# A change to a kernel

A Trainium2 kernel in raw Bass. Each change is traced through the code before it is run; then its result is given, and at the end why.

## The inputs

From the reference program:

~~~python
kernel_name = 'mk_conv_seq_d2_conv_nhwc512_r4_1bac5c'
~~~

The reference program's inputs, by name, type and shape:

~~~text
x: float32 [4, 16, 16, 128]
L0_conv_ln_g: float32 [128]
L0_conv_ln_b: float32 [128]
L0_conv_wq: float32 [128, 128]
L0_conv_bq: float32 [128]
L0_conv_wv: float32 [128, 128]
L0_conv_bv: float32 [128]
L0_conv_dw_w: float32 [128, 1, 7, 7]
L0_conv_dw_b: float32 [128]
L0_conv_pw_w: float32 [2, 128, 1, 1]
L0_conv_mq_w: float32 [128, 128]
L0_conv_mq_b: float32 [128]
L0_conv_mk_w: float32 [128, 128]
L0_conv_mk_b: float32 [128]
L0_conv_mv_w: float32 [128, 128]
L0_conv_mv_b: float32 [128]
L0_conv_mo_w: float32 [128, 128]
L0_conv_mo_b: float32 [128]
L0_conv_mlp_w: float32 [128, 128]
L0_conv_mlp_b: float32 [128]
L1_conv_gn_gamma: float32 [128]
L1_conv_gn_beta: float32 [128]
L1_conv_wq: float32 [128, 128]
L1_conv_bq: float32 [128]
L1_conv_wk: float32 [128, 128]
L1_conv_bk: float32 [128]
L1_conv_wv: float32 [128, 128]
L1_conv_bv: float32 [128]
L1_conv_wo: float32 [128, 128]
L1_conv_bo: float32 [128]
~~~

## The kernel

This version passes the check below. Parts that the changes do not touch are left out, as marked.

~~~python
from contextlib import ExitStack
import concourse.bass as bass
from concourse import mybir
from concourse.alu_op_type import AluOpType as ALU
F32 = mybir.dt.float32
BF16 = mybir.dt.bfloat16
ACT = mybir.ActivationFunctionType
AX = mybir.AxisListType
P = 128
B, H, W, C = 4, 16, 16, 128
HW = H * W
S = HW // P
T = B * S
NH = 8
HD = C // NH
G = 2
PAIRS = NH // 2
KS, R = 7, 2
OH, OW = H // R, W // R
PIX = OH * OW
VW = 2 * HD + 2
LN_EPS, GN_EPS = 1e-5, 1e-6
GROUP = C // 32
PHASES = R * R
BLK = C // PHASES
N_WARM = 8
def kernel_row(shift, phase):
    k = R * shift + phase + KS // 2
    return k if 0 <= k < KS else None
def reach(shift, n):
    return max(0, -shift), min(n, n - shift)
SHIFT_1D = range(-2, 2)
SHIFTS = sorted(((sy, sx) for sy in SHIFT_1D for sx in SHIFT_1D), key=lambda s: s != (0, 0))
WD_CHUNK = 4
PACKS = {
# ... lines 36 to 42 left out
ROWS = ["bq_conv", "ln_b", "mo_b", "bo1"]
def columns(parts):
    at, out = 0, {}
    for name, n in parts:
        out[name] = (at, at + n)
        at += n
    return out, at
PLACE = {pack: columns(parts) for pack, parts in PACKS.items()}
def build(nc, x, early, fold, mid, late, rows, ln_rows, out):
    ctx = ExitStack()
    with ctx:
        def sb(name, shape, dt=F32):
            return ctx.enter_context(nc.sbuf_tensor(name, shape, dt))
        def sem(name):
            return ctx.enter_context(nc.semaphore(name))
        bank0 = ctx.enter_context(nc.psum_tensor("bank0", [P, 512], F32))
        score = ctx.enter_context(nc.psum_tensor("score", [P, PAIRS, 512], F32))
        bank = [bank0] + [score[:, j] for j in range(PAIRS)] + [ctx.enter_context(nc.psum_tensor(f"bank{i}", [P, 512], F32)) for i in range(5, 8)]
# ... lines 61 to 65 left out
        ones_row = sb("ones_row", [1, P])
# ... lines 67 to 71 left out
        def w(name):
            for n, (at, _) in PLACE.items():
                if name in at:
                    return packs[n][:, at[name][0]:at[name][1]]
            raise KeyError(name)
        def r(name):
            i = ROWS.index(name)
            return row[:, i * C:(i + 1) * C]
# ... lines 80 to 91 left out
        w_vo = sb("w_vo", [P, C])
# ... lines 93 to 100 left out
        out_bias = sb("out_bias", [P, C])
# ... lines 102 to 127 left out
        zmv = sb("zmv", [P, T, 2])
        zve = sb("zve", [P, T])
        zrs = sb("zrs", [P, T])
        z_shift = sb("z_shift", [P, T])
        z_hat = sb("z_hat", [P, T, C])
# ... lines 133 to 151 left out
        stages = {
# ... lines 153 to 155 left out
            "folded weights": """colsum_mm colsum_ok qbias_mm qbias_ok foldq_mm m_q_ok cols_ok foldkv_mm m_kv_ok
                fold1_mm w_vo_ok cols1_ok outbias_mm outbias_ok msabias_mm msabias_ok mlpcol_ok mlpw_ok gamma_ok""",
            "convolution": """q_mm q_out wd_ok move_a move_v qph_a qph_v conv_mm gelu_ok""",
            "sampling": "coord_mm tanh_ok dx_ok dy_ok fx_ok ay_ok hx_ok hy_ok bilin_ok interp_mm sampled_ok",
            "queries, keys, values": "qh_mm qh_ok k_mm k_ok kblk_ok kblk_p v_mm v_even v_odd",
            "attention": """s_mm smax_ok ssub_ok pt_mm exp_ok av_mm recip_ok att_ok attt_mm attt_ok msa_mm xres_ok z_ok""",
            "norm of z and MLP": "zst_ok zmv_ok zve_ok zrs_ok zshift_ok zhat_ok zt_mm zt_ok mlp_mm gel_ok x1t_ok x1rows_mm x1res_ok",
            "group norm": "gst_ok gmv_ok dev_mm dev2_ok gvar_mm gve_ok gmean_ok grs_ok xgn_ok",
            "second attention": """qk_mm q1_ok k1_ok v1_mm v1_ok s1_mm nmax1_ok p1_ok p1t0_mm p1t1_mm p1t0_ok p1t1_ok
                av1_mm rec1_ok y_ok y_out""",
        }
        s = {n: sem(n) for group in stages.values() for n in group.split()}
        block = ctx.enter_context(nc.Block())
# ... lines 169 to 171 left out
        def halves(h):
            return slice(4 * h, 4 * h + 4)
        def conv_views(n, g, k):
            sy, sx = SHIFTS[n]
            y0, y1 = reach(sy, OH)
            x0, x1_ = reach(sx, OW)
            src = q_ph[:, g, k].rearrange("p (yb x) -> p yb x", x=OW)[:, G * (y0 + sy):G * (y1 + sy), x0 + sx:x1_ + sx]
            dst = bank[5][k * BLK:(k + 1) * BLK, 0:G * PIX].rearrange("p (yb x) -> p yb x", x=OW)[:, G * y0:G * y1, x0:x1_]
            return src, dst
        GN_SETS = [range(0, 2), range(2, 4)]
        def tile_bank(i):
            return bank[5 + i % 3]
        ATT_T, MSA = slice(HW, HW + P), slice(HW + P, HW + 2 * P)
        def value_half(copy, eng, e, g, done):
            h = slice(e * PIX, (e + 1) * PIX)
            eng.wait_ge(s["v_mm"], g + 1)
            eng.wait_ge(s["vones_set"], 1)
            if g == 1:
                eng.wait_ge(s["k_ok"], 1)
            copy(v_blk[h, 2 * g:2 * g + 2, :, e * HD:(e + 1) * HD].rearrange("p b j d -> p (b j) d"),
                 bank[0][h, 0:G * PAIRS * HD].rearrange("p (n d) -> p n d", d=HD)).then_inc(done, 1)
        def query_image(b):
            at = HW if b == 1 else 0
            return bank[max(b - 1, 0)][:, at:at + HW]
        def probs_out(copy, eng, b, t):
            eng.wait_ge(s[f"p1t{t}_mm"], b + 1)
            if b >= 2:
                eng.wait_ge(s["av1_mm"], 2 * (b - 2) + t + 1)
            copy(p1_t[:, b % 2, t].rearrange("p j q -> p (j q)"), bank[(2, 0)[t]][:, 0:HW]).then_inc(s[f"p1t{t}_ok"], 1)
        def av_bank(b, t):
            return bank[{(2, 1): 1, (3, 0): 3, (3, 1): 4}.get((b, t), 7)]
        def gn_bank(n):
            return bank[(1, 7)[n]]
        def zt_bank(b):
            return bank[2 if b % 2 == 0 else 7]
        @block.sync
        def _(sp):
            for b in range(G):
                sp.dma_start(x_hw[:, S * b:S * b + S, :], x_hw_dram[:, b]).then_inc(s[f"x_in{b}"], 16)
            sp.dma_start(packs["early"][:, :], early).then_inc(s["early_in"], 16)
            sp.dma_start(row[:, :], rows).then_inc(s["rows_in"], 16)
            sp.dma_start(x_hw[:, halves(1), :].rearrange("p (b s) c -> p b s c", s=S), x_hw_dram[:, G:B]).then_inc(s["x_in2"], 16)
            sp.dma_start(packs["fold"][:, :], fold).then_inc(s["fold_in"], 16)
            sp.dma_start(gb[:, :], ln_rows.partition_broadcast(P)).then_inc(s["lnrow_in"], 16)
            sp.dma_start(packs["mid"][:, :], mid).then_inc(s["mid_in"], 16)
            sp.dma_start(x_st[:, :, :], x_st_dram).then_inc(s["xst_in"], 16)
            sp.dma_start(packs["late"][:, :], late).then_inc(s["late_in"], 16)
            for b in range(B - 1):
                sp.wait_ge(s["y_ok"], 2 * b + 2)
                sp.dma_start(out_dram[:, b, :], y[:, 2 * b:2 * b + 2, :].rearrange("p s c -> p (s c)")).then_inc(s["y_out"], 16)
            for i in (T - 2, T - 1):
                sp.wait_ge(s["y_ok"], i + 1)
                t = i % S
                sp.dma_start(out_dram[:, B - 1, t * C:(t + 1) * C], y[:, i, :]).then_inc(s["y_out"], 16)
            sp.wait_ge(s["y_out"], 16 * (B + 1))
        @block.gpsimd
        def _(pool):
            pool.memset(warm[:, :], 0.0).then_inc(s["warm_set"], 1)
            pool.memset(ones_row[:, :], 1.0)
            pool.memset(ones_col[:, :], 1.0).then_inc(s["ones_set"], 1)
            pool.memset(eps[:, :], LN_EPS)
            pool.memset(neg_half[:, :], -0.5).then_inc(s["consts"], 1)
            pool.memset(v1[:, :, :, C:C + 1], 1.0).then_inc(s["v1ones_set"], 1)
            pool.memset(v_blk[:, :, :, 0:2 * HD], 0.0)
            pool.wait_ge(s["early_in"], 16)
            pool.wait_ge(s["hat_ok"], 4)
            for n in range(0, len(SHIFTS), WD_CHUNK):
                taps = w("dw_q")[:, n * PHASES:(n + WD_CHUNK) * PHASES]
                pool.tensor_tensor(wd[:, n:n + WD_CHUNK].rearrange("p n k j -> p (n k) j"),
                                   w("ident32").unsqueeze(1).to_broadcast([P, WD_CHUNK * PHASES, BLK]),
                                   taps.unsqueeze(2).to_broadcast([P, WD_CHUNK * PHASES, BLK]), ALU.mult).then_inc(s["wd_ok"], 1)
            def norm_affine(h):
                t = halves(h)
                pool.wait_ge(s["hat_a" if h else "hat_ok"], 4)
                pool.wait_ge(s["lnrow_in"], 16)
                pool.tensor_tensor(x_g[:, t], x_hat[:, t], gb[:, 0:C].unsqueeze(1).to_broadcast([P, 4, C]), ALU.mult).then_inc(s["xg_ok"], 1)
                pool.wait_ge(s["xg_ok"], h + 1)
                pool.tensor_tensor(x_ln[:, t], x_g[:, t], gb[:, C:2 * C].unsqueeze(1).to_broadcast([P, 4, C]), ALU.add).then_inc(s["xln_ok"], 1)
            norm_affine(0)
            pool.wait_ge(s["mid_in"], 16)
            pool.tensor_copy(v_blk[:, :, :, 2 * HD:VW],
                             w("ones_mask").unsqueeze(1).unsqueeze(1).to_broadcast([P, B, PAIRS, 2])).then_inc(s["vones_set"], 1)
            norm_affine(1)
            pool.wait_ge(s["bilin_ok"], G)
            pool.wait_ge(s["msabias_ok"], 1)
            pool.wait_ge(s["xst_in"], 16)
            pool.tensor_tensor(x_res[:, :, :], x_st[:, :, :].rearrange("p b (s c) -> p (b s) c", s=S),
                               msa_bias[:, :].unsqueeze(1).to_broadcast([P, T, C]), ALU.add).then_inc(s["xres_ok"], 1)
            pool.wait_ge(s["k_ok"], 1)
            pool.tensor_tensor(k_blk[:, :, G:B].rearrange("p e b q -> p e (b q)"), k_t[:, G:B].rearrange("p b q -> p (b q)").unsqueeze(1).to_broadcast([P, 2, G * PIX]),
                               w("head_of").unsqueeze(2).to_broadcast([P, 2, G * PIX]), ALU.mult).then_inc(s["kblk_p"], 1)
            pool.wait_ge(s["late_in"], 16)
            pool.tensor_scalar(mlp_wg[:, :], w("mlp_w"), w("ln_g"), None, ALU.mult).then_inc(s["mlpw_ok"], 1)
            def z_scale(b):
                pool.wait_ge(s["zve_ok"], b + 1)
                pool.tensor_tensor(zrs[:, 2 * b:2 * b + 2], zve[:, 2 * b:2 * b + 2], neg_half[:, 0:2], ALU.pow).then_inc(s["zrs_ok"], 1)
            def gn_pow(n):
                i = slice(GN_SETS[n].start, GN_SETS[n].stop)
                pool.wait_ge(s["gve_ok"], n + 1)
                pool.tensor_tensor(grs[:, i], gve[:, i], neg_half[:, i], ALU.pow).then_inc(s["grs_ok"], 1)
            z_scale(0)
            pool.tensor_scalar(wq1g[:, :], w("wq1"), w("gn_gamma"), None, ALU.mult)
            pool.tensor_scalar(wk1g[:, :], w("wk1"), w("gn_gamma"), None, ALU.mult)
            z_scale(1)
            z_scale(2)
            pool.wait_ge(s["w_vo_ok"], 1)
            pool.tensor_scalar(w_vog[:, :], w_vo[:, :], w("gn_gamma"), None, ALU.mult).then_inc(s["gamma_ok"], 1)
            z_scale(3)
            gn_pow(0)
            gn_pow(1)
        @block.scalar
        def _(act):
# ... lines 284 to 296 left out
            def phases_out(g):
                act.wait_ge(s["move_a"], g + 1)
                act.copy(q_ph[:, g, 0:2].rearrange("p k n -> p (k n)"), bank[3][:, 0:2 * G * PIX]).then_inc(s["qph_a"], 1)
            def gelu_half(g):
                act.wait_ge(s["conv_mm"], g + 1)
                act.activation(o_act[:, 2 * g:2 * g + 2].rearrange("c b y x -> c y b x"),
                               bank[5][:, 0:G * PIX].rearrange("c (y b x) -> c y b x", b=G, x=OW), ACT.Gelu, bias=w("dw_b")).then_inc(s["gelu_ok"], 1)
            def tanh_half(g):
                act.wait_ge(s["coord_mm"], g + 1)
                act.activation(tanh[:, g].rearrange("p d q -> p (d q)"), bank[(1, 0)[g]][:, 0:2 * G * PIX], ACT.Tanh).then_inc(s["tanh_ok"], 1)
            def hats_half(g):
                act.wait_ge(s["dy_ok"], g + 1)
                act.activation(abs_y[:, g], dist_y[:, g].rearrange("p s q -> p (s q)"), ACT.Abs).then_inc(s["ay_ok"], 1)
                act.wait_ge(s["ay_ok"], g + 1)
                act.activation(hat_y[:, g].rearrange("p s q -> p (s q)"), abs_y[:, g], ACT.Relu, scale=-1.0, bias=1.0).then_inc(s["hy_ok"], 1)
# ... lines 312 to 331 left out
            act.wait_ge(s["msabias_mm"], 1)
            act.copy(msa_bias[:, :], bank[6][:, 0:C]).then_inc(s["msabias_ok"], 1)
            act.activation(mlp_col[:, :], bank[6][:, C:C + 1], ACT.Identity, bias=w("mlp_b")).then_inc(s["mlpcol_ok"], 1)
            hats_half(1)
            def fold_out():
                act.wait_ge(s["fold1_mm"], 1)
                act.copy(w_vo[:, :], bank[0][:, 0:C]).then_inc(s["w_vo_ok"], 1)
                for j, name in enumerate(("bq1", "bk1")):
                    act.activation(cols1[:, j:j + 1], bank[0][:, C + j:C + j + 1], ACT.Identity, bias=w(name)).then_inc(s["cols1_ok"], 1)
            def query_out():
                act.wait_ge(s["qh_mm"], 2)
                act.activation(qh[:, 512:1024], bank[7][:, :], ACT.Identity, bias=cols[:, 0:1]).then_inc(s["qh_ok"], 1)
            def key_out():
                act.wait_ge(s["v_mm"], 2)
                act.activation(k_t[:, G:B, :].rearrange("c b q -> c (b q)"), bank[0][:, G * PIX:2 * G * PIX], ACT.Identity,
                               bias=cols[:, 1:2]).then_inc(s["k_ok"], 1)
            def exp_tile(i):
                act.wait_ge(s["pt_mm"], i + 1)
                if i >= 2:
                    act.wait_ge(s["av_mm"], i - 1)
                act.activation(p_t[:, i % 2].rearrange("p j q -> p (j q)"), tile_bank(i)[:, :], ACT.Exp).then_inc(s["exp_ok"], 1)
            def att_tile(i):
                act.wait_ge(s["attt_mm"], i + 1)
                if i >= 2:
                    act.wait_ge(s["msa_mm"], i - 1)
                act.copy(att_t[:, i % 2], tile_bank(i)[:, ATT_T]).then_inc(s["attt_ok"], 1)
            def zhat_image(b):
                act.wait_ge(s["zshift_ok"], b + 1)
                for i in (2 * b, 2 * b + 1):
                    act.activation(z_hat[:, i], z[:, i], ACT.Identity, scale=zrs[:, i:i + 1], bias=z_shift[:, i:i + 1]).then_inc(s["zhat_ok"], 1)
            def zt_image(b):
                act.wait_ge(s["zt_mm"], b + 1)
                act.copy(z_t[:, 2 * b:2 * b + 2, :].rearrange("c s q -> c (s q)"), zt_bank(b)[:, 0:HW]).then_inc(s["zt_ok"], 1)
            def gelu_image(b):
                act.wait_ge(s["mlp_mm"], b + 1)
                act.activation(gel_t[:, b], bank[3 + b][:, 0:HW], ACT.Gelu, bias=mlp_col[:, :]).then_inc(s["gel_ok"], 1)
            exp_tile(0)
            query_out()
            exp_tile(1)
            exp_tile(2)
            att_tile(0)
            key_out()
            value_half(act.copy, act, 1, 1, s["v_odd"])
            exp_tile(3)
# ... lines 376 to 383 left out
            exp_tile(7)
            att_tile(5)
            act.activation(scratch[:, 3:4], eps[:, :], ACT.Gelu)
            zhat_image(1)
            zt_image(0)
            att_tile(6)
            act.wait_ge(s["mlpcol_ok"], 1)
            gelu_image(0)
            zt_image(1)
            att_tile(7)
            gelu_image(1)
            fold_out()
            zhat_image(2)
            act.wait_ge(s["outbias_mm"], 1)
            act.copy(out_bias[:, :], bank[0][:, 0:C]).then_inc(s["outbias_ok"], 1)
            zt_image(2)
            gelu_image(2)
            zt_image(3)
            gelu_image(3)
            def value_copy(b):
                act.wait_ge(s["v1_mm"], b + 1)
                act.copy(v1[:, b, :, 0:C], bank[1][:, 0:HW].rearrange("p (s c) -> p s c", s=S)).then_inc(s["v1_ok"], 1)
            def exp_image(b):
                act.wait_ge(s["nmax1_ok"], b + 1)
                if b >= 2:
                    act.wait_ge(s["p1t1_mm"], b - 1)
                for t in range(S):
                    act.activation(p1[:, b % 2, t], bank[5 + b % 2][:, t * HW:(t + 1) * HW], ACT.Exp,
                                   bias=nmax1[:, 2 * b + t:2 * b + t + 1]).then_inc(s["p1_ok"], 1)
            def probs_image(b, tiles=range(S)):
                for t in tiles:
                    probs_out(act.copy, act, b, t)
# ... lines 416 to 428 left out
        def _(dve):
            def project_images(g):
                dve.wait_ge(s["qbias_ok"], 1)
                for b in range(G * g, G * g + G):
                    dve.wait_ge(s["q_mm"], max(b + 1, 2))
                    dve.scalar_tensor_tensor(
                        out=q_conv[:, g].rearrange("c (n b x) -> c n b x", b=G, x=R * OW)[:, :, b % G], in0=query_image(b).rearrange("c (n x) -> c n x", x=R * OW), scalar=w("ln_g"),
                        in1=q_bias[:, :].rearrange("c (n x) -> c n x", x=R * OW),
                        op0=ALU.mult, op1=ALU.add).then_inc(s["q_out"], 1)
# ... lines 438 to 459 left out
            def phases_out(g):
                dve.wait_ge(s["move_v"], g + 1)
                dve.tensor_copy(q_ph[:, g, 2:4].rearrange("p k n -> p (k n)"), bank[4][:, 0:2 * G * PIX]).then_inc(s["qph_v"], 1)
# ... lines 463 to 467 left out
            def rows_apart(g):
                dve.wait_ge(s["tanh_ok"], g + 1)
                dve.wait_ge(s["mid_in"], 16)
                dve.scalar_tensor_tensor(out=dist_y[:, g], in0=tanh[:, g, 1].unsqueeze(1).to_broadcast([P, S, G * PIX]), scalar=scale,
                                         in1=gy, op0=ALU.mult, op1=ALU.add).then_inc(s["dy_ok"], 1)
            def sample_weights(g):
                dve.scalar_tensor_tensor(out=dist_x[:, g], in0=tanh[:, g, 0], scalar=scale,
                                         in1=gx, op0=ALU.mult, op1=ALU.add).then_inc(s["dx_ok"], 1)
                dve.wait_ge(s["dx_ok"], g + 1)
                dve.tensor_scalar(falling_x[:, g], dist_x[:, g], -1.0, 1.0, ALU.mult, ALU.add).then_inc(s["fx_ok"], 1)
                dve.wait_ge(s["fx_ok"], g + 1)
                dve.scalar_tensor_tensor(out=hat_x[:, g], in0=dist_x[:, g], scalar=1.0,
                                         in1=falling_x[:, g], op0=ALU.add, op1=ALU.min).then_inc(s["hx_ok"], 1)
            def bilinear(g):
                dve.wait_ge(s["hx_ok"], g + 1)
                dve.wait_ge(s["hy_ok"], g + 1)
                dve.scalar_tensor_tensor(out=bilin[:, g], in0=hat_x[:, g].unsqueeze(1).to_broadcast([P, S, G * PIX]), scalar=0.0,
                                         in1=hat_y[:, g], op0=ALU.max, op1=ALU.mult).then_inc(s["bilin_ok"], 1)
            def sample_out(g):
                dve.wait_ge(s["interp_mm"], g + 1)
                dve.tensor_copy(sampled[:, 2 * g:2 * g + 2, :].rearrange("p b t -> p (b t)"), bank[0][:, 0:G * PIX]).then_inc(s["sampled_ok"], 1)
# ... lines 489 to 498 left out
            value_half(dve.tensor_copy, dve, 0, 0, s["v_even"])
            scores = score[:, :, 0:2 * PIX].rearrange("p j (e q) -> p j e q", q=PIX)
            def max_tile(i):
                dve.wait_ge(s["s_mm"], PAIRS * (i + 1))
                dve.tensor_reduce(smax[:, i % 2].rearrange("p (j e) -> p j e", e=2), scores, AX.X, ALU.max).then_inc(s["smax_ok"], 1)
            def shift_tile(i):
                dve.wait_ge(s["smax_ok"], i + 1)
                if i >= 2:
                    dve.wait_ge(s["pt_mm"], i - 1)
                dve.tensor_tensor(s_sub[:, i % 2].rearrange("p (j e) q -> p j e q", e=2), scores,
                                  smax[:, i % 2].rearrange("p (j e) -> p j e", e=2).unsqueeze(3).to_broadcast([P, PAIRS, 2, PIX]),
                                  ALU.subtract).then_inc(s["ssub_ok"], 1)
            def av(i):
                return tile_bank(i)[:, 0:PAIRS * VW].rearrange("p (j d) -> p j d", d=VW)
            def recip_tile(i):
                dve.wait_ge(s["av_mm"], i + 1)
                dve.reciprocal(recip[:, i % 2].rearrange("p (j e) -> p j e", e=2), av(i)[:, :, 2 * HD:VW]).then_inc(s["recip_ok"], 1)
            def norm_tile(i):
                dve.wait_ge(s["recip_ok"], i + 1)
                if i >= 2:
                    dve.wait_ge(s["attt_mm"], i - 1)
                dve.tensor_tensor(att[:, i % 2].rearrange("p (j e d) -> p j e d", j=PAIRS, e=2),
                                  av(i)[:, :, 0:2 * HD].rearrange("p j (e d) -> p j e d", e=2),
                                  recip[:, i % 2].rearrange("p (j e) -> p j e", e=2).unsqueeze(3).to_broadcast([P, PAIRS, 2, HD]),
                                  ALU.mult).then_inc(s["att_ok"], 1)
            def z_tile(i):
                dve.wait_ge(s["msa_mm"], i + 1)
                dve.wait_ge(s["xres_ok"], 1)
                dve.tensor_tensor(z[:, i], tile_bank(i)[:, MSA], x_res[:, i], ALU.add).then_inc(s["z_ok"], 1)
            def z_stats(i):
                dve.wait_ge(s["z_ok"], i + 1)
                dve.bn_stats(zst[:, i], z[:, i]).then_inc(s["zst_ok"], 1)
            def z_aggr(i):
                dve.wait_ge(s["zst_ok"], i + 1)
                dve.bn_aggr(zmv[:, i], zst[:, i]).then_inc(s["zmv_ok"], 1)
            def z_var(b):
                dve.wait_ge(s["zmv_ok"], 2 * b + 2)
                dve.tensor_scalar(zve[:, 2 * b:2 * b + 2], zmv[:, 2 * b:2 * b + 2, 1], LN_EPS, None, ALU.add).then_inc(s["zve_ok"], 1)
            def zhat_image(b):
                dve.wait_ge(s["zrs_ok"], b + 1)
                for i in (2 * b, 2 * b + 1):
                    dve.tensor_scalar(z_hat[:, i], z[:, i], zmv[:, i, 0:1], zrs[:, i:i + 1], ALU.subtract, ALU.mult).then_inc(s["zhat_ok"], 1)
            def z_offset(b):
                dve.wait_ge(s["zrs_ok"], b + 1)
                dve.scalar_tensor_tensor(out=z_shift[:, 2 * b:2 * b + 2], in0=zmv[:, 2 * b:2 * b + 2, 0], scalar=-1.0, in1=zrs[:, 2 * b:2 * b + 2],
                                         op0=ALU.mult, op1=ALU.mult).then_inc(s["zshift_ok"], 1)
            def x1_image(b):
                dve.wait_ge(s["gel_ok"], b + 1)
                dve.tensor_tensor(x1_t[:, b], gel_t[:, b], zt_bank(b)[:, HW:2 * HW], ALU.add).then_inc(s["x1t_ok"], 1)
            def x1_residual(b):
                dve.wait_ge(s["x1rows_mm"], b + 1)
                dve.wait_ge(s["outbias_ok"], 1)
                dve.tensor_tensor(x1_res[:, 2 * b:2 * b + 2], bank[3 + b][:, HW:2 * HW].rearrange("p (s c) -> p s c", s=S),
                                  out_bias[:, :].unsqueeze(1).to_broadcast([P, S, C]), ALU.add).then_inc(s["x1res_ok"], 1)
            def gn_stats(b):
                dve.wait_ge(s["x1t_ok"], b + 1)
                dve.bn_stats(gst[:, b], x1_t[:, b]).then_inc(s["gst_ok"], 1)
            def gn_aggr(b):
                dve.wait_ge(s["gst_ok"], b + 1)
                dve.bn_aggr(gmv[:, b], gst[:, b]).then_inc(s["gmv_ok"], 1)
            def gn_square(n):
                dve.wait_ge(s["dev_mm"], n + 1)
                for b in GN_SETS[n]:
                    dve.tensor_scalar(dev2[:, b:b + 1], bank[0][:, b:b + 1], bank[0][:, b:b + 1], None, ALU.mult).then_inc(s["dev2_ok"], 1)
            def gn_var(n):
                i = slice(GN_SETS[n].start, GN_SETS[n].stop)
                dve.wait_ge(s["gvar_mm"], n + 1)
                dve.tensor_scalar(gve[:, i], gn_bank(n)[:, B + i.start:B + i.stop], GN_EPS, None, ALU.add).then_inc(s["gve_ok"], 1)
                dve.tensor_copy(gmean[:, i], gn_bank(n)[:, i]).then_inc(s["gmean_ok"], 1)
            def norm_image(b):
                n = b // 2
                dve.wait_ge(s["gmean_ok"], n + 1)
                dve.wait_ge(s["grs_ok"], n + 1)
                dve.tensor_scalar(x_gn[:, b], x1_t[:, b], gmean[:, b:b + 1], grs[:, b:b + 1],
                                  ALU.subtract, ALU.mult).then_inc(s["xgn_ok"], 1)
            def project_out(b):
                dve.wait_ge(s["qk_mm"], b + 1)
                dve.wait_ge(s["cols1_ok"], 2)
                dve.tensor_scalar(q1[:, b], bank[3 + b % 2][:, 0:HW], cols1[:, 0:1], C ** -0.5, ALU.add, ALU.mult).then_inc(s["q1_ok"], 1)
                dve.tensor_scalar(k1[:, b], bank[3 + b % 2][:, HW:2 * HW], cols1[:, 1:2], None, ALU.add).then_inc(s["k1_ok"], 1)
            def max_image(b):
                t = slice(2 * b, 2 * b + 2)
                dve.wait_ge(s["s1_mm"], b + 1)
                dve.tensor_reduce(nmax1[:, t], bank[5 + b % 2][:, :].rearrange("p (t m) -> p t m", t=2), AX.X, ALU.max,
                                  negate=True).then_inc(s["nmax1_ok"], 1)
            def finish_tile(b, t):
                i = 2 * b + t
                dve.wait_ge(s["x1res_ok"], b + 1)
                dve.wait_ge(s["av1_mm"], i + 1 if b >= 2 else 2 * b + 2)
                dve.reciprocal(rec1[:, i:i + 1], av_bank(b, t)[:, t * HW + C:t * HW + C + 1]).then_inc(s["rec1_ok"], 1)
                dve.wait_ge(s["rec1_ok"], i + 1)
                dve.scalar_tensor_tensor(out=y[:, i], in0=av_bank(b, t)[:, t * HW:t * HW + C], scalar=rec1[:, i:i + 1], in1=x1_res[:, i],
                                         op0=ALU.mult, op1=ALU.add).then_inc(s["y_ok"], 1)
            def finish_image(b):
                for t in range(S):
                    finish_tile(b, t)
# ... lines 595 to 602 left out
            shift_tile(2)
            recip_tile(0)
            norm_tile(0)
            sample_out(1)
            max_tile(3)
            shift_tile(3)
            recip_tile(1)
            z_tile(0)
            norm_tile(1)
            value_half(dve.tensor_copy, dve, 0, 1, s["v_even"])
            max_tile(4)
            z_stats(0)
            shift_tile(4)
            z_tile(1)
            recip_tile(2)
            z_aggr(0)
            norm_tile(2)
            max_tile(5)
            z_stats(1)
            shift_tile(5)
            z_tile(2)
            recip_tile(3)
            z_aggr(1)
            norm_tile(3)
            z_var(0)
            max_tile(6)
            z_stats(2)
            shift_tile(6)
            z_tile(3)
            recip_tile(4)
            z_aggr(2)
            norm_tile(4)
            z_offset(0)
            max_tile(7)
            z_stats(3)
            shift_tile(7)
            z_tile(4)
            recip_tile(5)
            z_aggr(3)
            norm_tile(5)
            z_var(1)
            z_stats(4)
            z_tile(5)
            recip_tile(6)
            z_aggr(4)
            norm_tile(6)
# ... lines 649 to 653 left out
            norm_tile(7)
            z_tile(6)
            z_stats(6)
            x1_image(0)
            z_offset(2)
            gn_stats(0)
            x1_image(1)
            gn_aggr(0)
            gn_stats(1)
            z_tile(7)
            gn_aggr(1)
            z_stats(7)
            z_aggr(6)
            gn_square(0)
            z_aggr(7)
            z_var(3)
            x1_residual(0)
            gn_var(0)
            x1_image(2)
            zhat_image(3)
            norm_image(0)
            norm_image(1)
            gn_stats(2)
            x1_residual(1)
            x1_image(3)
            gn_stats(3)
            gn_aggr(2)
            gn_aggr(3)
            x1_residual(2)
            gn_square(1)
# ... lines 684 to 703 left out
        def _(pe):
            def mm(o, l, r_, start=True, stop=True, **k):
                return pe.matmul(o, l, r_, start=start, stop=stop, **k)
            def keep_warm(n, at=4):
                for _ in range(n):
                    mm(bank[at][:, :], warm[:, :], warm[:, :].unsqueeze(1).to_broadcast([P, 4, P]))
# ... lines 710 to 730 left out
            def conv_half(g, first, last):
                if first == 0:
                    pe.wait_ge(s["qph_a"], g + 1)
                    pe.wait_ge(s["qph_v"], g + 1)
                    if g == 1:
                        pe.wait_ge(s["gelu_ok"], 1)
                for n in range(first, last):
                    if g == 0 and (n == 0 or n % WD_CHUNK == 0):
                        pe.wait_ge(s["wd_ok"], n // WD_CHUNK + 1)
                    for k in range(PHASES):
                        src, dst = conv_views(n, g, k)
                        m = mm(dst, wd[:, n, k], src, start=(n == 0), stop=(n == len(SHIFTS) - 1), skip_group_check=True)
                if last == len(SHIFTS):
                    m.then_inc(s["conv_mm"], 1)
            def fold_keys():
                a0 = PLACE["fold"][0]["mk_w"][0]
                pe.wait_ge(s["fold_in"], 16)
                mm(bank[7][:, 0:2 * C], w("wvT"), packs["fold"][:, a0:a0 + 2 * C]).then_inc(s["foldkv_mm"], 1)
            def fold_query():
                pe.wait_ge(s["fold_in"], 16)
                mm(bank[6][:, 0:C], w("wqT"), w("mq_w"))
                mm(bank[6][:, C:C + 1], w("mq_w"), w("bq"))
                mm(bank[6][:, C + 1:C + 2], w("mk_w"), w("bv"))
                mm(bank[6][:, C + 2:C + 3], w("mv_w"), w("bv")).then_inc(s["foldq_mm"], 1)
# ... lines 755 to 773 left out
            def query_half(h):
                pe.wait_ge(s["m_q_ok"], 1)
                pe.wait_ge(s["xln_ok"], h + 1)
                if h == 1:
                    pe.wait_ge(s["kblk_ok"], 1)
                mm(bank[(4, 7)[h]][:, :], m_q[:, :], x_ln[:, halves(h), :].rearrange("p t c -> p (t c)")).then_inc(s["qh_mm"], 1)
            def coord_half(g):
                pe.wait_ge(s["gelu_ok"], g + 1)
                if g == 1:
                    pe.wait_ge(s["v_even"], 1)
                    pe.wait_ge(s["v_odd"], 1)
                for d in range(2):
                    m = mm(bank[(1, 0)[g]][:, d * G * PIX:(d + 1) * G * PIX], w("pw")[:, 1 - d:2 - d].to_broadcast([P, P]),
                           o_act[:, 2 * g:2 * g + 2].rearrange("c b y x -> c (b y x)"))
                m.then_inc(s["coord_mm"], 1)
            def residual_bias():
                pe.wait_ge(s["cols_ok"], 3)
                pe.wait_ge(s["mid_in"], 16)
                mm(bank[6][:, 0:C], cols[:, 2:3].to_broadcast([P, P]), w("mo_w"), stop=False)
                mm(bank[6][:, 0:C], ones_row[:, :], r("mo_b"), start=False)
                pe.wait_ge(s["late_in"], 16)
                mm(bank[6][:, C:C + 1], w("mlp_w"), w("ln_b")).then_inc(s["msabias_mm"], 1)
            def fold_second():
                pe.wait_ge(s["late_in"], 16)
                pe.wait_ge(s["v_even"], G)
                pe.wait_ge(s["v_odd"], G)
                mm(bank[0][:, 0:C], w("wv1T"), w("wo1"))
                mm(bank[0][:, C:C + 1], w("wq1"), w("gn_beta"))
                m = mm(bank[0][:, C + 1:C + 2], w("wk1"), w("gn_beta"))
                m.then_inc(s["fold1_mm"], 1)
            def sample_half(g):
                pe.wait_ge(s["bilin_ok"], g + 1)
                for b in range(G):
                    for t in range(S):
                        for e in range(2):
                            m = mm(bank[0][e * PIX:(e + 1) * PIX, b * PIX:(b + 1) * PIX], bilin[:, g, t, b * PIX:(b + 1) * PIX],
                                   x_hw[:, 2 * (G * g + b) + t].rearrange("p (t e) -> p t e", e=2)[:, :, e],
                                   start=(t == 0), stop=(t == S - 1))
                m.then_inc(s["interp_mm"], 1)
            def key_half(g):
                pe.wait_ge(s["sampled_ok"], g + 1)
                pe.wait_ge(s["m_kv_ok"], 1)
                if g == 1:
                    pe.wait_ge(s["sampled_ok"], 2)
                mm(bank[(7, 0)[g]][:, g * G * PIX:(g + 1) * G * PIX], m_kv[:, 0:C], sampled[:, 2 * g:2 * g + 2, :].rearrange("p b t -> p (b t)")).then_inc(s["k_mm"], 1)
                for b in range(G):
                    for e in range(2):
                        m = mm(bank[0][e * PIX:(e + 1) * PIX, b * PIX:(b + 1) * PIX], sampled[:, G * g + b],
                               m_kv[:, C:2 * C].rearrange("p (j e d) -> p j e d", j=PAIRS, e=2)[:, :, e])
                m.then_inc(s["v_mm"], 1)
            def score_tile(i):
                b = i // S
                pe.wait_ge(s["kblk_ok" if b < G else "kblk_p"], 1)
                if i % 4 == 0:
                    pe.wait_ge(s["qh_ok"], i // 4 + 1)
                if i >= 1:
                    pe.wait_ge(s["ssub_ok"], i)
                for j in range(PAIRS):
                    h = slice(j * 2 * HD, (j + 1) * 2 * HD)
                    mm(bank[1 + j][:, 0:2 * PIX], qh[h, i * P:(i + 1) * P], k_blk[h, :, b],
                       tile_position=(j * 2 * HD, 0)).then_inc(s["s_mm"], 1)
            def transpose_scores(i):
                pe.wait_ge(s["ssub_ok"], i + 1)
                if i == 0:
                    pe.wait_ge(s["gelu_ok"], G)
                if i == 1:
                    pe.wait_ge(s["mlpcol_ok"], 1)
                if i == 2:
                    pe.wait_ge(s["qh_ok"], 2)
                if i >= 3:
                    pe.wait_ge(s["z_ok"], i - 2)
                for j in range(PAIRS):
                    m = pe.transpose(tile_bank(i)[:, j * P:(j + 1) * P],
                                     s_sub[:, i % 2, 2 * j:2 * j + 2].rearrange("p h q -> p (h q)"), w("ident"))
                m.then_inc(s["pt_mm"], 1)
            def value_tile(i):
                b = i // S
                pe.wait_ge(s["exp_ok"], i + 1)
                pe.wait_ge(s["v_even"], b // G + 1)
                pe.wait_ge(s["v_odd"], b // G + 1)
                for j in range(PAIRS):
                    m = mm(tile_bank(i)[:, j * VW:(j + 1) * VW], p_t[:, i % 2, j], v_blk[:, b, j])
                m.then_inc(s["av_mm"], 1)
            def att_transpose(i):
                pe.wait_ge(s["att_ok"], i + 1)
                pe.transpose(tile_bank(i)[:, ATT_T], att[:, i % 2], w("ident")).then_inc(s["attt_mm"], 1)
            def out_project(i):
                pe.wait_ge(s["attt_ok"], i + 1)
                mm(tile_bank(i)[:, MSA], att_t[:, i % 2], w("mo_w")).then_inc(s["msa_mm"], 1)
            def z_transpose(b):
                pe.wait_ge(s["z_ok"], 2 * b + 2)
                if b == 0:
                    pe.wait_ge(s["ssub_ok"], T)
                elif b == 1:
                    pe.wait_ge(s["z_ok"], 3 * S)
                else:
                    pe.wait_ge(s["x1t_ok"], b - 1)
                for t in range(S):
                    pe.transpose(zt_bank(b)[:, HW + t * P:HW + (t + 1) * P], z[:, 2 * b + t], w("ident"))
                pe.wait_ge(s["zhat_ok"], 2 * b + 2)
                for t in range(S):
                    m = pe.transpose(zt_bank(b)[:, t * P:(t + 1) * P], z_hat[:, 2 * b + t], w("ident"))
                m.then_inc(s["zt_mm"], 1)
            def mlp_image(b):
                pe.wait_ge(s["zt_ok"], b + 1)
                pe.wait_ge(s["mlpw_ok"], 1)
                if b < 2:
                    pe.wait_ge(s["ssub_ok"], T)
                else:
                    pe.wait_ge(s["z_ok"], T - 3 + b)
                mm(bank[3 + b][:, 0:HW], mlp_wg[:, :], z_t[:, 2 * b:2 * b + 2, :].rearrange("c s q -> c (s q)")).then_inc(s["mlp_mm"], 1)
            N = len(SHIFTS)
            conv_half(0, 0, 6)
            move_half(1)
            conv_half(0, 6, N)
            fold_keys()
# ... lines 890 to 899 left out
            coord_half(1)
            score_tile(1)
            query_half(1)
            transpose_scores(0)
            score_tile(2)
            transpose_scores(1)
            value_tile(0)
            sample_half(1)
            score_tile(3)
            transpose_scores(2)
            att_transpose(0)
            value_tile(1)
            out_project(0)
            key_half(1)
            transpose_scores(3)
            score_tile(4)
            att_transpose(1)
            value_tile(2)
            out_project(1)
            score_tile(5)
# ... lines 920 to 933 left out
            def x1_transpose(b):
                pe.wait_ge(s["x1t_ok"], b + 1)
                for t in range(S):
                    m = pe.transpose(bank[3 + b][:, HW + t * P:HW + (t + 1) * P], x1_t[:, b, t * P:(t + 1) * P], w("ident"))
                m.then_inc(s["x1rows_mm"], 1)
            def gn_mean(n):
                i = slice(GN_SETS[n].start, GN_SETS[n].stop)
                pe.wait_ge(s["gmv_ok"], i.stop)
                if n == 0:
                    pe.wait_ge(s["outbias_ok"], 1)
                    pe.wait_ge(s["ssub_ok"], T)
                else:
                    pe.wait_ge(s["x1t_ok"], B)
                mm(bank[0][:, i], w("group_rest"), gmv[:, i, 0]).then_inc(s["dev_mm"], 1)
                mm(gn_bank(n)[:, i], w("group_mean"), gmv[:, i, 0])
                mm(gn_bank(n)[:, B + i.start:B + i.stop], w("group_mean"), gmv[:, i, 1], stop=False)
            def gn_spread(n):
                i = slice(GN_SETS[n].start, GN_SETS[n].stop)
                pe.wait_ge(s["dev2_ok"], i.stop)
                mm(gn_bank(n)[:, B + i.start:B + i.stop], w("group_mean"), dev2[:, i], start=False).then_inc(s["gvar_mm"], 1)
            def project_qk(b):
                pe.wait_ge(s["xgn_ok"], b + 1)
                pe.wait_ge(s["gamma_ok"], 1)
                if b < 2:
                    pe.wait_ge(s["x1res_ok"], b + 1)
                else:
                    pe.wait_ge(s["k1_ok"], b - 1)
                mm(bank[3 + b % 2][:, 0:HW], wq1g[:, :], x_gn[:, b])
                mm(bank[3 + b % 2][:, HW:2 * HW], wk1g[:, :], x_gn[:, b]).then_inc(s["qk_mm"], 1)
            def project_v(b):
                if b == 0:
                    pe.wait_ge(s["gmean_ok"], 1)
                else:
                    pe.wait_ge(s["v1_ok"], b)
                for t in range(S):
                    m = mm(bank[1][:, t * C:(t + 1) * C], x_gn[:, b, t * P:(t + 1) * P], w_vog[:, :])
                m.then_inc(s["v1_mm"], 1)
            def score_image(b):
                pe.wait_ge(s["q1_ok"], b + 1)
                pe.wait_ge(s["k1_ok"], b + 1)
                if b < 2:
                    pe.wait_ge(s["x1res_ok"], b + 3)
                else:
                    pe.wait_ge(s["p1_ok"], 2 * (b - 1))
                for t in range(S):
                    m = mm(bank[5 + b % 2][:, t * HW:(t + 1) * HW], q1[:, b, t * P:(t + 1) * P], k1[:, b])
                m.then_inc(s["s1_mm"], 1)
            def transpose_tile(b, t):
                pe.wait_ge(s["p1_ok"], 2 * b + t + 1)
                if b >= 1:
                    pe.wait_ge(s[f"p1t{t}_ok"], b)
                elif t == 0:
                    pe.wait_ge(s["x1t_ok"], 3)
                else:
                    pe.wait_ge(s["dev2_ok"], B)
                for j in range(S):
                    m = pe.transpose(bank[(2, 0)[t]][:, j * P:(j + 1) * P], p1[:, b % 2, t, j * P:(j + 1) * P], w("ident"))
                m.then_inc(s[f"p1t{t}_mm"], 1)
            def transpose_image(b):
                for t in range(S):
                    transpose_tile(b, t)
            def value_rows(b, t):
                pe.wait_ge(s["v1_ok"], b + 1)
                pe.wait_ge(s["v1ones_set"], 1)
                pe.wait_ge(s[f"p1t{t}_ok"], b + 1)
                if (b, t) == (0, 0):
                    pe.wait_ge(s["gmean_ok"], 2)
                elif t == 0 and b < 3:
                    pe.wait_ge(s["y_ok"], 2 * b)
                elif b == 3:
                    pe.wait_ge(s["k1_ok"], 3 + t)
                elif b == 2:
                    pe.wait_ge(s["v1_ok"], B)
                for j in range(S):
                    m = mm(av_bank(b, t)[:, t * HW:t * HW + C + 1], p1_t[:, b % 2, t, j], v1[:, b, j], start=(j == 0), stop=(j == S - 1))
                m.then_inc(s["av1_mm"], 1)
            def value_image(b):
                for t in range(S):
                    value_rows(b, t)
            def output_bias():
                pe.wait_ge(s["w_vo_ok"], 1)
                pe.wait_ge(s["cols1_ok"], 2)
                mm(bank[0][:, 0:C], w("bv1").to_broadcast([P, P]), w("wo1"), stop=False)
                mm(bank[0][:, 0:C], w("gn_beta").to_broadcast([P, P]), w_vo[:, :], start=False, stop=False)
                mm(bank[0][:, 0:C], ones_row[:, :], r("bo1"), start=False).then_inc(s["outbias_mm"], 1)
            transpose_scores(7)
            att_transpose(5)
            value_tile(6)
            out_project(5)
            z_transpose(0)
            value_tile(7)
            att_transpose(6)
            z_transpose(1)
            mlp_image(0)
            out_project(6)
            att_transpose(7)
            mlp_image(1)
            fold_second()
            out_project(7)
            keep_warm(2, 1)
            output_bias()
            x1_transpose(0)
            x1_transpose(1)
            keep_warm(2, 1)
            z_transpose(2)
            gn_mean(0)
            mlp_image(2)
            gn_spread(0)
            z_transpose(3)
            mlp_image(3)
            project_qk(0)
            project_v(0)
            x1_transpose(2)
            project_qk(1)
            gn_mean(1)
            x1_transpose(3)
            score_image(0)
            gn_spread(1)
            project_v(1)
            score_image(1)
            transpose_image(0)
            project_qk(2)
            value_image(0)
            project_v(2)
# ... lines 1058 to 1069 left out
def kernel(**inputs):
# ... lines 1071 to 1087 left out
    const["grid_x"] = (np.tile(centre, G * OH)[None, :] - (p % W)[:, None]).astype(f32)
    const["grid_y"] = np.concatenate([np.tile(np.repeat(centre, OW), G)[None, :] - (t * (P // W) + p // W)[:, None]
# ... lines 1090 to 1120 left out
    args = [nc.dram_tensor(n, a.shape, mybir.dt.from_np(a.dtype), kind="ExternalInput").ap() for n, a in arrays.items()]
    out = nc.dram_tensor("out", (B, HW, C), F32, kind="ExternalOutput").ap()
# ... lines 1123 to 1126 left out
~~~

## The check

Each version is built for the chip and then run in the instruction-level simulator with its race detector on. The run must end, and the outputs must be finite and agree with the reference within bounds. A version can fail by a data race, a semaphore race, a deadlock, NaN or inf, wrong values, a read of memory that it has not written, or a refusal by the build. The simulator fills memory that was never written with NaN and refuses most reads of bytes that still belong to an earlier tile. The race detector takes semaphore waits and drains, with what follows from them, as order. Queue order serves between TensorE's matmuls and transposes, except in the row-tile case below; on another engine it does not order a compute instruction's write after an earlier compute instruction's read, whatever the distance. It also counts as data races, when nothing orders them, two engines on one PSUM bank and 32-partition quadrant, reads included; two matmuls from different row tiles of one tiling mode into one bank and quadrant; and two Pool instructions in which different Q7 cores both read or both write the same 16 partitions, the cores being counted from each operand's start partition. A wait on an engine's compute instruction covers its earlier compute instructions. Most reads of SBUF or PSUM bytes last written under another tensor's name are refused, padding included.

## Change 1, to the kernel above

~~~diff
--- before.py
+++ after.py
@@ -159,7 +159,7 @@
             "sampling": "coord_mm tanh_ok dx_ok dy_ok fx_ok ay_ok hx_ok hy_ok bilin_ok interp_mm sampled_ok",
             "queries, keys, values": "qh_mm qh_ok k_mm k_ok kblk_ok kblk_p v_mm v_even v_odd",
             "attention": """s_mm smax_ok ssub_ok pt_mm exp_ok av_mm recip_ok att_ok attt_mm attt_ok msa_mm xres_ok z_ok""",
-            "norm of z and MLP": "zst_ok zmv_ok zve_ok zrs_ok zshift_ok zhat_ok zt_mm zt_ok mlp_mm gel_ok x1t_ok x1rows_mm x1res_ok",
+            "norm of z and MLP": "zst_ok zmv_ok zve_ok zrs_ok zshift_ok zhat_ok zhat_v zt_mm zt_ok mlp_mm gel_ok x1t_ok x1rows_mm x1res_ok",
             "group norm": "gst_ok gmv_ok dev_mm dev2_ok gvar_mm gve_ok gmean_ok grs_ok xgn_ok",
             "second attention": """qk_mm q1_ok k1_ok v1_mm v1_ok s1_mm nmax1_ok p1_ok p1t0_mm p1t1_mm p1t0_ok p1t1_ok
                 av1_mm rec1_ok y_ok y_out""",
@@ -180,7 +180,7 @@
             return src, dst
         GN_SETS = [range(0, 2), range(2, 4)]
         def tile_bank(i):
-            return bank[5 + i % 3]
+            return bank[(5, 6, 7, 0)[i % 4]]
         ATT_T, MSA = slice(HW, HW + P), slice(HW + P, HW + 2 * P)
         def value_half(copy, eng, e, g, done):
             h = slice(e * PIX, (e + 1) * PIX)
@@ -203,7 +203,7 @@
         def gn_bank(n):
             return bank[(1, 7)[n]]
         def zt_bank(b):
-            return bank[2 if b % 2 == 0 else 7]
+            return bank[(2, 6, 2, 7)[b]]
         @block.sync
         def _(sp):
             for b in range(G):
@@ -366,6 +366,7 @@
                 act.wait_ge(s["mlp_mm"], b + 1)
                 act.activation(gel_t[:, b], bank[3 + b][:, 0:HW], ACT.Gelu, bias=mlp_col[:, :]).then_inc(s["gel_ok"], 1)
             exp_tile(0)
+            fold_out()
             query_out()
             exp_tile(1)
             exp_tile(2)
@@ -387,15 +388,14 @@
             zhat_image(1)
             zt_image(0)
             att_tile(6)
+            zt_image(1)
             act.wait_ge(s["mlpcol_ok"], 1)
             gelu_image(0)
-            zt_image(1)
             att_tile(7)
             gelu_image(1)
-            fold_out()
+            act.wait_ge(s["outbias_mm"], 1)
+            act.copy(out_bias[:, :], bank[5][:, 0:C]).then_inc(s["outbias_ok"], 1)
             zhat_image(2)
-            act.wait_ge(s["outbias_mm"], 1)
-            act.copy(out_bias[:, :], bank[0][:, 0:C]).then_inc(s["outbias_ok"], 1)
             zt_image(2)
             gelu_image(2)
             zt_image(3)
@@ -537,7 +537,7 @@
             def zhat_image(b):
                 dve.wait_ge(s["zrs_ok"], b + 1)
                 for i in (2 * b, 2 * b + 1):
-                    dve.tensor_scalar(z_hat[:, i], z[:, i], zmv[:, i, 0:1], zrs[:, i:i + 1], ALU.subtract, ALU.mult).then_inc(s["zhat_ok"], 1)
+                    dve.tensor_scalar(z_hat[:, i], z[:, i], zmv[:, i, 0:1], zrs[:, i:i + 1], ALU.subtract, ALU.mult).then_inc(s["zhat_v"], 1)
             def z_offset(b):
                 dve.wait_ge(s["zrs_ok"], b + 1)
                 dve.scalar_tensor_tensor(out=z_shift[:, 2 * b:2 * b + 2], in0=zmv[:, 2 * b:2 * b + 2, 0], scalar=-1.0, in1=zrs[:, 2 * b:2 * b + 2],
@@ -606,10 +606,10 @@
             sample_out(1)
             max_tile(3)
             shift_tile(3)
+            value_half(dve.tensor_copy, dve, 0, 1, s["v_even"])
             recip_tile(1)
             z_tile(0)
             norm_tile(1)
-            value_half(dve.tensor_copy, dve, 0, 1, s["v_even"])
             max_tile(4)
             z_stats(0)
             shift_tile(4)
@@ -657,24 +657,24 @@
             x1_image(0)
             z_offset(2)
             gn_stats(0)
+            z_tile(7)
+            gn_aggr(0)
             x1_image(1)
-            gn_aggr(0)
+            z_stats(7)
             gn_stats(1)
-            z_tile(7)
+            z_aggr(6)
+            z_aggr(7)
             gn_aggr(1)
-            z_stats(7)
-            z_aggr(6)
-            gn_square(0)
-            z_aggr(7)
             z_var(3)
             x1_residual(0)
+            gn_square(0)
+            x1_residual(1)
             gn_var(0)
-            x1_image(2)
             zhat_image(3)
             norm_image(0)
             norm_image(1)
+            x1_image(2)
             gn_stats(2)
-            x1_residual(1)
             x1_image(3)
             gn_stats(3)
             gn_aggr(2)
@@ -795,14 +795,16 @@
                 mm(bank[6][:, C:C + 1], w("mlp_w"), w("ln_b")).then_inc(s["msabias_mm"], 1)
             def fold_second():
                 pe.wait_ge(s["late_in"], 16)
-                pe.wait_ge(s["v_even"], G)
-                pe.wait_ge(s["v_odd"], G)
+                pe.wait_ge(s["tanh_ok"], G)
                 mm(bank[0][:, 0:C], w("wv1T"), w("wo1"))
                 mm(bank[0][:, C:C + 1], w("wq1"), w("gn_beta"))
                 m = mm(bank[0][:, C + 1:C + 2], w("wk1"), w("gn_beta"))
                 m.then_inc(s["fold1_mm"], 1)
             def sample_half(g):
                 pe.wait_ge(s["bilin_ok"], g + 1)
+                if g == 1:
+                    pe.wait_ge(s["w_vo_ok"], 1)
+                    pe.wait_ge(s["cols1_ok"], 2)
                 for b in range(G):
                     for t in range(S):
                         for e in range(2):
@@ -840,8 +842,11 @@
                     pe.wait_ge(s["mlpcol_ok"], 1)
                 if i == 2:
                     pe.wait_ge(s["qh_ok"], 2)
-                if i >= 3:
-                    pe.wait_ge(s["z_ok"], i - 2)
+                if i == 3:
+                    pe.wait_ge(s["v_even"], G)
+                    pe.wait_ge(s["v_odd"], G)
+                if i >= 4:
+                    pe.wait_ge(s["z_ok"], i - 3)
                 for j in range(PAIRS):
                     m = pe.transpose(tile_bank(i)[:, j * P:(j + 1) * P],
                                      s_sub[:, i % 2, 2 * j:2 * j + 2].rearrange("p h q -> p (h q)"), w("ident"))
@@ -866,11 +871,14 @@
                     pe.wait_ge(s["ssub_ok"], T)
                 elif b == 1:
                     pe.wait_ge(s["z_ok"], 3 * S)
-                else:
-                    pe.wait_ge(s["x1t_ok"], b - 1)
+                elif b == 2:
+                    pe.wait_ge(s["x1t_ok"], 1)
                 for t in range(S):
                     pe.transpose(zt_bank(b)[:, HW + t * P:HW + (t + 1) * P], z[:, 2 * b + t], w("ident"))
-                pe.wait_ge(s["zhat_ok"], 2 * b + 2)
+                if b < 3:
+                    pe.wait_ge(s["zhat_ok"], 2 * b + 2)
+                else:
+                    pe.wait_ge(s["zhat_v"], S)
                 for t in range(S):
                     m = pe.transpose(zt_bank(b)[:, t * P:(t + 1) * P], z_hat[:, 2 * b + t], w("ident"))
                 m.then_inc(s["zt_mm"], 1)
@@ -880,7 +888,8 @@
                 if b < 2:
                     pe.wait_ge(s["ssub_ok"], T)
                 else:
-                    pe.wait_ge(s["z_ok"], T - 3 + b)
+                    pe.wait_ge(s["x1t_ok"], b - 1)
+                    pe.wait_ge(s["outbias_ok"], 1)
                 mm(bank[3 + b][:, 0:HW], mlp_wg[:, :], z_t[:, 2 * b:2 * b + 2, :].rearrange("c s q -> c (s q)")).then_inc(s["mlp_mm"], 1)
             N = len(SHIFTS)
             conv_half(0, 0, 6)
@@ -903,14 +912,15 @@
             transpose_scores(0)
             score_tile(2)
             transpose_scores(1)
+            fold_second()
             value_tile(0)
             sample_half(1)
             score_tile(3)
             transpose_scores(2)
+            key_half(1)
             att_transpose(0)
             value_tile(1)
             out_project(0)
-            key_half(1)
             transpose_scores(3)
             score_tile(4)
             att_transpose(1)
@@ -940,8 +950,7 @@
                 i = slice(GN_SETS[n].start, GN_SETS[n].stop)
                 pe.wait_ge(s["gmv_ok"], i.stop)
                 if n == 0:
-                    pe.wait_ge(s["outbias_ok"], 1)
-                    pe.wait_ge(s["ssub_ok"], T)
+                    pe.wait_ge(s["z_ok"], T)
                 else:
                     pe.wait_ge(s["x1t_ok"], B)
                 mm(bank[0][:, i], w("group_rest"), gmv[:, i, 0]).then_inc(s["dev_mm"], 1)
@@ -1011,11 +1020,10 @@
                 for t in range(S):
                     value_rows(b, t)
             def output_bias():
-                pe.wait_ge(s["w_vo_ok"], 1)
-                pe.wait_ge(s["cols1_ok"], 2)
-                mm(bank[0][:, 0:C], w("bv1").to_broadcast([P, P]), w("wo1"), stop=False)
-                mm(bank[0][:, 0:C], w("gn_beta").to_broadcast([P, P]), w_vo[:, :], start=False, stop=False)
-                mm(bank[0][:, 0:C], ones_row[:, :], r("bo1"), start=False).then_inc(s["outbias_mm"], 1)
+                pe.wait_ge(s["z_ok"], T - 3)
+                mm(bank[5][:, 0:C], w("bv1").to_broadcast([P, P]), w("wo1"), stop=False)
+                mm(bank[5][:, 0:C], w("gn_beta").to_broadcast([P, P]), w_vo[:, :], start=False, stop=False)
+                mm(bank[5][:, 0:C], ones_row[:, :], r("bo1"), start=False).then_inc(s["outbias_mm"], 1)
             transpose_scores(7)
             att_transpose(5)
             value_tile(6)
@@ -1028,27 +1036,26 @@
             out_project(6)
             att_transpose(7)
             mlp_image(1)
-            fold_second()
+            output_bias()
             out_project(7)
-            keep_warm(2, 1)
-            output_bias()
             x1_transpose(0)
             x1_transpose(1)
-            keep_warm(2, 1)
+            keep_warm(1, 2)
+            gn_mean(0)
+            keep_warm(1, 2)
+            gn_spread(0)
             z_transpose(2)
-            gn_mean(0)
             mlp_image(2)
-            gn_spread(0)
             z_transpose(3)
+            project_qk(0)
             mlp_image(3)
-            project_qk(0)
             project_v(0)
             x1_transpose(2)
+            gn_mean(1)
             project_qk(1)
-            gn_mean(1)
             x1_transpose(3)
+            gn_spread(1)
             score_image(0)
-            gn_spread(1)
             project_v(1)
             score_image(1)
             transpose_image(0)
~~~

### Trace

1. Hunks in order.
- New semaphore `zhat_v`.
- `tile_bank` becomes banks 5, 6, 7, 0 by `i % 4`. Tiles 0..7 sit in 5, 6, 7, 0, 5, 6, 7, 0.
- `zt_bank` becomes 2, 6, 2, 7.
- ACT: `fold_out()` moves after `exp_tile(0)`, `zt_image(1)` before `gelu_image(0)`, and the out_bias copy reads bank 5, before `zhat_image(2)`.
- DVE: `zhat_image` increments `zhat_v`. `value_half(...,0,1)` moves before `recip_tile(1)`, and the tail from `z_tile(7)` to `x1_image(2)` is reordered.
- PE: `fold_second` waits on `tanh_ok`, and `sample_half(1)` gains two waits. The waits of `transpose_scores`, `z_transpose`, `mlp_image` and `gn_mean` change.
- PE: `output_bias` uses bank 5. The order changes near tile 1 and in the tail, with `keep_warm` into bank 2.

2. `fold_second` writes bank 0, columns 0 to 129, now early. Could earlier bank-0 data still be read? `coord_half(1)` waited for `v_even` 1 and `v_odd` 1, then wrote bank 0 columns 0:256. Only `tanh_half(1)` reads those, and `tanh_ok >= 2` covers it. Weights are covered by `late_in`. ACT's `fold_out` waits for `fold1_mm`, so it inherits `late_in`.

3. After that comes `sample_half(1)`, again in bank 0 columns 0:128. Its new waits `w_vo_ok` 1 and `cols1_ok` 2 are exactly the three ACT reads in `fold_out`. Can they deadlock? ACT reaches `fold_out` after `exp_tile(0)`, which needs `pt_mm` 1, and `transpose_scores(0)` precedes on PE. `hats_half(1)` is before `exp_tile(0)`, so `bilin_ok` 2 is not blocked.

4. `key_half(1)` moved before `att_transpose(0)`. It needs `sampled_ok` 2. DVE reaches `sample_out(1)` after `recip_tile(0)` (`av_mm` 1, earlier on PE), `norm_tile(0)` and `interp_mm` 2, also earlier. It overwrites bank 0 columns 0:256; the sampled read and the fold reads are both waited for.
DVE then does max and shift 3 (`score_tile(3)` is earlier on PE) and `value_half(0,1)`, waiting for `v_mm` 2 and `k_ok` 1. ACT's `key_out` follows `att_tile(0)`, which needs `att_transpose(0)`. That needs `att_ok` 1, already issued by DVE. No cycle. `key_out` reads all partitions, then DVE reads 0:64 after `k_ok` while ACT reads 64:128, which are different quadrants.

5. Tile 3 in bank 0: `transpose_scores(3)` waits for `v_even` 2 and `v_odd` 2. Is the `key_out` read covered? `v_odd` 2 comes from ACT after `key_out`, so yes. On PE, everything these halves need lies before `transpose_scores(3)`: `key_half(1)`, `att_transpose(0)`.
Tile 4 (bank 5) waits for `z_ok` 1, the last read of tile 0. Tile 5 waits for 2, tile 6 for 3, tile 7 for 4 (tile 3, bank 0). Each index matches `i-4+1`. The hidden middle of the PE order is not guessed at; the waits sit inside the functions.

6. Does the looser z wait break a double buffer? `s_sub`, `p_t`, `att`, `att_t` carry their own `pt_mm`, `av_mm`, `attt_mm`, `msa_mm` waits. `recip[i % 2]` has no direct wait. In the printed order `att_transpose(1)` (waits for `att_ok` 2) precedes `value_tile(2)`, whose `av_mm` gates `recip_tile(2)`. At the end `att_transpose(5)` precedes `value_tile(7)`, so `norm_tile(5)` is ordered before `recip_tile(7)`.

7. Image transposes. `z_transpose(1)` enters bank 6, last used by tile 5; `z_ok >= 6` covers it. `zhat_ok` 4 comes from `zhat_image(1)` on ACT. `zt_image(1)` now precedes `gelu_image(0)`; it needs `zt_mm` 2, and `z_transpose(1)` needs nothing from `gelu_image(0)`. `att_tile(6)` before it needs `att_transpose(6)`, earlier on PE.
`z_transpose(3)` in bank 7 has no x1 wait. Bank 7 held tile 6 only, and `z_ok >= 8` covers that. Image 1 is no longer there.

8. `mlp_image` writes `bank[3 + b]`, hence banks 5 and 6 for images 2 and 3. Image 2: bank 5 was last used by `output_bias`, read by ACT; `outbias_ok` closes it. Image 3: bank 6 held image 1. `x1t_ok >= 2` covers `x1_image(1)`, which waited for `gel_ok` 2, and ACT read `zt_image(1)` before that.
`score_image(0)` and `(1)` wait for `x1res_ok` 3 and 4, after those uses.

9. `output_bias` in bank 5 waits for `z_ok >= 5`, tile 4's last read. The removed waits on `w_vo_ok` and `cols1_ok` were already performed on PE in `sample_half(1)`. The accumulation starts once and adds twice, with no other bank-5 matmul between. ACT reaches `outbias_mm` after `gelu_image(1)`, and `mlp_image(1)` precedes on PE.

10. Does DVE's `z_tile(7)` before `x1_image(1)` hang? It needs `out_project(7)`, hence `att_tile(7)`, behind `gelu_image(0)` on ACT. `mlp_image(0)` and `att_transpose(7)` are issued earlier, and `x1_image(0)` needs only `gel_ok` 1. No cycle.
PE's `x1_transpose(0)`, `(1)` need `x1t_ok` 1 and 2, both reachable then. `keep_warm(1, 2)` overwrites bank 2 after `x1t_ok` 2, so both readers of image 0 have ended.

11. `gn_mean(0)` waits for `gmv_ok` 2 and `z_ok` 8: tile 7's bank 0 is free, and bank 1's scores precede `z_tile(7)` on DVE. Between mean and spread only bank 2 is written, so bank 1's bits stay set. DVE reaches `gn_square(0)` after `x1_residual(0)`, satisfiable by the earlier `x1_transpose(0)` and `outbias_ok`. `x1_residual(1)` likewise.
`gn_var(0)` needs `gvar_mm` 1, earlier than `z_transpose(2)` on PE. `zhat_image(3)` then needs `zrs_ok` 4. Pool's `z_scale(3)` waits for `zve_ok` 4 and `w_vo_ok`, both given. The DVE order puts `norm_image(0)` before `x1_image(2)`, and `project_qk(0)` before `mlp_image(3)` needs `xgn_ok` 1, `gamma_ok`, `x1res_ok` 1, with no dependence on `mlp_image(3)`.

12. Is `zhat_ok` ambiguous? `z_offset(0)` and `(2)` are printed and ACT runs images 1 and 2; image 0's call is left out, with its ACT-side `zshift_ok` prepared. DVE's printed call is image 3 alone, so `zhat_v >= 2` is exact and the reordered image 3 cannot satisfy the count for image 2.

13. `gn_mean(1)` before `project_qk(1)` waits for `gmv_ok` 4 and `x1t_ok` 4. `x1_image(3)` needs `gelu_image(3)`, and `mlp_image(3)` is earlier on PE. DVE then needs `x1rows_mm` 3 for `x1_residual(2)`: `x1_transpose(2)` is earlier too. `gn_spread(1)` waits for `dev2_ok` 4, printed directly after. Bank 7 is untouched between mean and spread; `x1_transpose(3)` uses bank 6, `project_qk(1)` bank 4. `project_v(0)` in bank 1 waits for `gmean_ok` 1, and `transpose_tile(0,0)` in bank 2 for `x1t_ok` 3. An earlier `gn_spread(1)` only relaxes the hidden DVE part.

14. No fault was found. The riskiest new access is bank 0 as a tile bank; `pe.wait_ge(s["v_odd"], G)` with `v_even` closes tile 3 and `z_ok >= i - 3` tile 7. Bank 6 for image 1 is closed by `x1t_ok >= b - 1`. The residual risk is in left-out order lines. The forecast is a pass.

Verdict before the run: it passes the check (chance of passing: 90 in 100).

### Result

The version passed the check. It also gave the right result on a Trainium2 chip.

## Why change 1 passed

A near version failed with a semaphore race:

~~~text
SemaphoreRace: DVE (I-562) increments semaphore 190:zhat_ok from 6 to 7 and is not ordered after PE (I-1182)'s wait for it >= 6, which can be met by Activation (I-252) (incremented it to 5), Activation (I-253) (incremented it to 6) and also by Activation (I-252) (incremented it to 5) and this update: on hardware the wait may pass after either.
~~~

From that version to this one (the hunks that bear on the fault; 10 others are left out):

~~~diff
--- before.py
+++ after.py
@@ -160,5 +160,5 @@
             "queries, keys, values": "qh_mm qh_ok k_mm k_ok kblk_ok kblk_p v_mm v_even v_odd",
             "attention": """s_mm smax_ok ssub_ok pt_mm exp_ok av_mm recip_ok att_ok attt_mm attt_ok msa_mm xres_ok z_ok""",
-            "norm of z and MLP": "zst_ok zmv_ok zve_ok zrs_ok zshift_ok zhat_ok zt_mm zt_ok mlp_mm gel_ok x1t_ok x1rows_mm x1res_ok",
+            "norm of z and MLP": "zst_ok zmv_ok zve_ok zrs_ok zshift_ok zhat_ok zhat_v zt_mm zt_ok mlp_mm gel_ok x1t_ok x1rows_mm x1res_ok",
             "group norm": "gst_ok gmv_ok dev_mm dev2_ok gvar_mm gve_ok gmean_ok grs_ok xgn_ok",
             "second attention": """qk_mm q1_ok k1_ok v1_mm v1_ok s1_mm nmax1_ok p1_ok p1t0_mm p1t1_mm p1t0_ok p1t1_ok
@@ -538,5 +538,5 @@
                 dve.wait_ge(s["zrs_ok"], b + 1)
                 for i in (2 * b, 2 * b + 1):
-                    dve.tensor_scalar(z_hat[:, i], z[:, i], zmv[:, i, 0:1], zrs[:, i:i + 1], ALU.subtract, ALU.mult).then_inc(s["zhat_ok"], 1)
+                    dve.tensor_scalar(z_hat[:, i], z[:, i], zmv[:, i, 0:1], zrs[:, i:i + 1], ALU.subtract, ALU.mult).then_inc(s["zhat_v"], 1)
             def z_offset(b):
                 dve.wait_ge(s["zrs_ok"], b + 1)
@@ -869,9 +872,12 @@
                 elif b == 1:
                     pe.wait_ge(s["z_ok"], 3 * S)
-                else:
-                    pe.wait_ge(s["x1t_ok"], b - 1)
+                elif b == 2:
+                    pe.wait_ge(s["x1t_ok"], 1)
                 for t in range(S):
                     pe.transpose(zt_bank(b)[:, HW + t * P:HW + (t + 1) * P], z[:, 2 * b + t], w("ident"))
-                pe.wait_ge(s["zhat_ok"], 2 * b + 2)
+                if b < 3:
+                    pe.wait_ge(s["zhat_ok"], 2 * b + 2)
+                else:
+                    pe.wait_ge(s["zhat_v"], S)
                 for t in range(S):
                     m = pe.transpose(zt_bank(b)[:, t * P:(t + 1) * P], z_hat[:, 2 * b + t], w("ident"))
~~~

The weakest place is the PE's wait for image 2's `z_hat`. The change moves `gn_mean(0)` and `gn_spread(0)` ahead of `z_transpose(2)` on PE, and moves `x1_image(2)` behind `zhat_image(3)` on DVE. In the earlier passing kernel, `x1_image(2)` stood first. Its `gel_ok` wait followed `mlp_image(2)`, hence the PE's `zhat_ok` wait for image 2. `gn_var(0)` also waited for a `gn_spread(0)` issued after that wait. Both orders are gone.

The near version still let DVE's image 3 increment `zhat_ok`. The message gives the case: the wait for >= 6 can be met by both Activation increments, or by the one to 5 plus DVE's. In the second case ACT's second tile of image 2 may be unwritten when PE transposes it.

This version counts DVE's two increments through `.then_inc(s["zhat_v"], 1)` and waits with `pe.wait_ge(s["zhat_v"], S)`. In the printed lines ACT alone then meets `zhat_ok` for images 1 and 2; image 0's call is left out. The deciding rule comes from the message: an increment that the wait is not meant to count, but that could help meet it, must be ordered after the wait or after the increments that the wait counts. The near version on a chip: not run.

The trace in hindsight. The forecast was right. Step 12 decided it: "the reordered image 3 cannot satisfy the count for image 2" is exactly what the near version's message shows going wrong, though the step did not list the lost orders through `x1_image(2)` and `gn_spread(0)`, and step 14 ranked bank 0 as the greater risk.

Step 7 is false in "Bank 7 held tile 6 only": `(5, 6, 7, 0)[i % 4]` puts tiles 2 and 6 there, and `query_half(1)` writes it too. Tile 6 is the last tile there, so `z_ok` >= 8 still closes it.

Steps 5, 12 and 13 rested partly on left-out lines; the pass settles those doubts for the checker.

To carry over. When producers on two engines share a counting semaphore and the program order is changed, check that the later image's increments are still ordered after the wait for the earlier image or after the increments that this wait counts; otherwise restore that order with a wait, or give each producer its own semaphore.
